# A change to a kernel

A Trainium2 kernel in raw Bass. Each change is traced through the code before it is run; then its result is given, and at the end why.

## The inputs

From the reference program:

~~~python
kernel_name = 'mk_gnn_preln_d2_gnn_r32_8db48f'
~~~

The reference program's inputs, by name, type and shape:

~~~text
x: float32 [625, 512]
src: int32 [10000]
dst: int32 [10000]
edge_type_3: int32 [10000]
node_type_3: int32 [625]
L0_gnn_W_rel: float32 [3, 512, 512]
L0_gnn_b_rel: float32 [3, 512]
L0_gnn_W_self: float32 [3, 512, 512]
L0_gnn_b_self: float32 [3, 512]
L1_gnn_W_qkv: float32 [1536, 512]
L1_gnn_b_qkv: float32 [1536]
L1_gnn_W_ff: float32 [512, 512]
L1_gnn_b_ff: float32 [512]
~~~

## The kernel

This version passes the check below. Parts that the changes do not touch are left out, as marked.

~~~python
from contextlib import ExitStack
import concourse.bass as bass
from concourse import mybir
F32 = mybir.dt.float32
F32R = mybir.dt.float32r
F16 = mybir.dt.float16
F8 = mybir.dt.float8e4
I32 = mybir.dt.int32
ALU = mybir.AluOpType
ACT = mybir.ActivationFunctionType
AX = mybir.AxisListType
P = 128
# ... lines 13 to 15 left out
def gnn_kernel(nc, x_d, src_d, dst_d, etype_d, ntype_d, wrel_d, brel_d, wself_d, bself_d,
               wqkv_d, bqkv_d, wff_d, bff_d, out_d):
    N, D = x_d.shape
    E = src_d.shape[0]
    R = wrel_d.shape[0]
    T = wself_d.shape[0]
    DK = 64
    H = D // DK
    KD = D // P
    NT = -(-N // P)
    NP = NT * P
    LAST = N - (NT - 1) * P
    EC = -(-E // P)
    ETAIL = E - (EC - 1) * P
    WIN = 32
    NW = NP // WIN
    G = 6
# ... lines 33 to 38 stand in the diff
            return ctx.enter_context(nc.sbuf_tensor(name, shape, dt))
        def sem(name):
            return ctx.enter_context(nc.semaphore(name))
        xs = sb("xs", [P, NT, D], F32)
        ident = sb("ident", [P, P], F32)
        ident16 = sb("ident16", [P, P], F16)
        b0 = sb("b0", [R + T, D], F32)
# ... lines 46 to 49 left out
        edge_keys = sb("edge_keys", [P, 2, 96], F32)
        ntype_i = sb("ntype_i", [NT, P], I32)
        ntype_f = sb("ntype_f", [NT, P], F32)
        type_mask = sb("type_mask", [P, NT, T], F32)
        mask6 = sb("mask6", [P, NT, R + T], F16)
        sel6 = sb("sel6", [P, R, R + T], F16)
        cnt6 = sb("cnt6", [R + T, NP], F32)
        bqkv_r = sb("bqkv_r", [3 * KD, P], F32)
        bqk = sb("bqk", [P, 2 * KD], F32)
# ... lines 59 to 62 left out
        win_c = sb("win_c", [NW, 4], F32)
        bounds = sb("bounds", [1, 3, 32], I32)
        bounds_f = sb("bounds_f", [1, 4, 32], F32)
# ... lines 66 to 71 stand in the diff
        denom = sb("denom", [P, NT, H], F32)
        recip = sb("recip", [P, 2, H], F32)
        norm = sb("norm", [P, 2, H], F32)
        Z_BYTES = 2 * KD * NP * 4
        W_BYTES = 2 * KD * D * 4
        RAW_BYTES = KD * D * 4
# ... lines 78 to 80 left out
        def place(name, offset, shape, dt):
            t = nc.alloc_sbuf_tensor_at(name, shape, dt, offset=arena0 + offset)
            return t
        o_z1, o_z0 = 0, Z_BYTES
        o_w = 2 * Z_BYTES
        o_raw = o_w + 2 * W_BYTES
        o_r4 = o_raw + 2 * RAW_BYTES + 2048
        o_ss = o_r4 + 4 * 4 * D * 2 * 4
        hT = place("hT", o_z1, [P, 2, KD, NP], F32R)
        zT = [place("zT_even", o_z0, [P, 2, KD, NP], F32R), place("zT_odd", o_z1, [P, 2, KD, NP], F32R)]
        h2T = place("h2T", o_z1, [P, 2, KD, NP], F32R)
        w_hl = [place(f"w_hl{i}", o_w + i * W_BYTES, [P, 2, KD, D], F32R) for i in range(2)]
        raw = [place(f"raw{i}", o_raw + i * RAW_BYTES, [P, KD, D], F32) for i in range(2)]
# ... lines 94 to 105 stand in the diff
        q_st = place("q_st", o_z0, [P, H, NP], F32R)
        k_hi = place("k_hi", o_z0 + 20480, [P, H, NP], F32R)
# ... lines 108 to 119 stand in the diff
        s_nodes = sem("s_nodes")
        s_x = sem("s_x")
        s_bias = sem("s_bias")
        s_raw = [sem("s_raw0"), sem("s_raw1")]
# ... lines 124 to 136 stand in the diff
        s_wlo = sem("s_wlo")
        s_unit = sem("s_unit")
        s_uhi = sem("s_uhi")
        s_ufree = sem("s_ufree")
        s_gemm = sem("s_gemm")
        s_acc = sem("s_acc")
        s_mc = sem("s_mc")
        s_ln = sem("s_ln")
        s_h16lo = sem("s_h16lo")
        s_mask = sem("s_mask")
        s_qk = sem("s_qk")
# ... lines 148 to 151 left out
        s_exp = sem("s_exp")
        s_tr = sem("s_tr")
# ... lines 154 to 162 left out
        s_ff = sem("s_ff")
        s_xb = sem("s_xb")
# ... lines 165 to 218 stand in the diff
            sp.wait_ge(s_fill, 3)
            for k, arr in enumerate((dst_d, etype_d, src_d)):
                k = (1, 2, 0)[k]
                sp.dma_start(edges_i[0:EC - 1, k, :],
                             arr[0:(EC - 1) * P].rearrange("(c p) -> c p", p=P)).then_inc(s_edges, 16)
                sp.dma_start(edges_i[EC - 1:EC, k, 0:ETAIL],
# ... lines 225 to 231 stand in the diff
                    w = wself_d[q].rearrange("(k p) n -> p k n", p=P)
                elif q < NWT:
# ... lines 234 to 246 left out
        def _(pool):
# ... lines 248 to 266 left out
            nc.gpsimd.tensor_copy(ident16[:], ident[:]).then_inc(s_fill, 1)
            nc.gpsimd.memset(sel6[:], 0.0).then_inc(s_fill, 1)
            nc.gpsimd.memset(mask6[:], 0.0).then_inc(s_fill, 1)
            nc.gpsimd.memset(eps_c[:], EPS).then_inc(s_fill, 1)
# ... lines 271 to 280 stand in the diff
                pool.wait_ge(s_ln, n + 1)
# ... lines 282 to 294 stand in the diff
                        pool.wait_ge(s_kcl, 2 * a + hh)
                    nc.gpsimd.tensor_copy(k_lo[other:other + 64, 2 * a + hh, :],
                                          k_lo[me:me + 64, 2 * a + hh, :].bitcast(F32)).then_inc(s_kcl, 1)
# ... lines 298 to 304 left out
        def _(act):
# ... lines 306 to 313 left out
            act.dma_start(b0[0:R, :], brel_d).then_inc(s_bias, 16)
            act.dma_start(b0[R:R + T, :], bself_d).then_inc(s_bias, 16)
            act.dma_start(bqkv_r[:], bqkv_d.rearrange("(o p) -> o p", p=P)).then_inc(s_bias, 16)
            act.dma_start(bv_rows[:], bqkv_d[2 * D:3 * D].partition_broadcast(P)).then_inc(s_bias, 16)
# ... lines 318 to 327 stand in the diff
                nc.scalar.activation(rstd[:, layer, t0:t1, 0], mv[:, layer, t0:t1, 1], ACT.Sqrt,
                                     bias=eps_c[:]).then_inc(s_std, 1)
            def store_window(w):
                act.wait_ge(s_win, w + 1)
                nc.scalar.activation(adjT[:, :, :, w * WIN:(w + 1) * WIN],
                                     banks[:, w % 2, 0:NT * R * WIN].rearrange("p (t r i) -> p t r i", t=NT, r=R),
                                     ACT.Copy).then_inc(s_adj, 1)
# ... lines 335 to 343 stand in the diff
                    return
                act.wait_ge(s_unit, number[u] + 1)
                if kind == "hT":
                    it = u[1]
                    ins = nc.scalar.activation(hT[:, 0, :, it * P:(it + 1) * P],
                                               bank(u).rearrange("p (k i) -> p k i", k=KD), ACT.Relu)
                elif kind == "h2T":
                    it = u[1]
                    ins = nc.scalar.activation(h2T[:, 0, :, it * P:(it + 1) * P],
                                               bank(u).rearrange("p (k i) -> p k i", k=KD), ACT.Relu)
                elif kind == "z":
                    _, r, dt, half = u
                    ins = nc.scalar.activation(zT[r % 2][:, 0, dt, half * HALF:(half + 1) * HALF],
                                               bank(u)[:, 0:HALF], ACT.Copy)
                elif kind == "wt":
                    _, g, kt = u
                    if u == ("wt", 0, 0):
                        act.wait_ge(s_mask, len(m_units))
                    to = wqkvT[:, 0, kt, g * D:(g + 1) * D] if g < 3 else wffT[:, 0, kt, :]
# ... lines 363 to 390 stand in the diff
                    if n_ln >= 2:
                        act.wait_ge(s_mask, n_ln - 1)
# ... lines 393 to 401 left out
                unit_part(u)
                if u[0] == "k" and u[2] == 1:
# ... lines 404 to 410 stand in the diff
            for step in attention:
                kind, n = step
# ... lines 413 to 421 stand in the diff
                    act.wait_ge(s_tr, n + 1)
                    if 4 * n + 3 >= NT * H:
                        act.wait_ge(s_pv, (4 * n + 3 - NT * H) // (2 * NT) + 1)
# ... lines 425 to 439 left out
        def _(dve):
            links = [0]
            def chain(ins):
                links[0] += 1
                ins.then_inc(s_chain, 1)
                dve.wait_ge(s_chain, links[0])
            dve.wait_ge(s_edges, 96)
            dve.wait_ge(s_fill, 11)
            nc.vector.tensor_reduce(chunk_mm[:, 0:1], edges_i[:, 1, :], AX.X, ALU.min).then_inc(s_keys, 1)
            nc.vector.tensor_reduce(chunk_mm[:, 1:2], edges_i[:, 1, :], AX.X, ALU.max).then_inc(s_keys, 1)
            nc.vector.tensor_copy(edges_f[:, 0, :], edges_i[:, 0, :]).then_inc(s_keys, 1)
            nc.vector.scalar_tensor_tensor(out=edges_f[:, 1, :], in0=edges_i[:, 2, :], scalar=float(NP),
# ... lines 452 to 457 stand in the diff
            chain(nc.vector.tensor_scalar(cover[:, 0, :], low, win_iota[:, 1:2], None, ALU.is_lt))
            chain(nc.vector.scalar_tensor_tensor(out=cover[:, 1, :], in0=high, scalar=win_iota[:, 0:1],
                                                 in1=cover[:, 0, :], op0=ALU.is_ge, op1=ALU.mult))
            chain(nc.vector.tensor_tensor_reduce(cover[:, 2, :], cover[:, 1, :], c_iota[:, 0, :], 1.0, 0.0,
                                                 ALU.mult, ALU.max, win_c[:, 1:2]))
# ... lines 463 to 469 stand in the diff
            chain(nc.vector.scalar_tensor_tensor(out=bounds_f[:, 2, 0:NW], in0=bounds_f[:, 0, 0:NW], scalar=1.0,
# ... lines 471 to 474 left out
            nc.vector.tensor_copy(bounds[:, 0, 0:NW], bounds_f[:, 0, 0:NW]).then_inc(s_keys, 1)
# ... lines 476 to 523 stand in the diff
                    nc.vector.tensor_tensor(
# ... lines 525 to 528 left out
            def unit_part(u):
# ... lines 530 to 534 left out
                if kind in ("hT", "h2T"):
                    it = u[1]
                    to = hT if kind == "hT" else h2T
# ... lines 538 to 540 left out
                    ).then_inc(s_ufree, 1)
                elif kind == "self":
                    _, t, it = u
                    m = type_mask[:, it, t:t + 1]
                    if t == 0:
                        nc.vector.tensor_scalar(self_sum[:, it, :], b, m, None, ALU.mult).then_inc(s_ufree, 1)
                    else:
                        dve.wait_ge(s_ufree, number[("self", t - 1, it)] + 1)
                        nc.vector.scalar_tensor_tensor(out=self_sum[:, it, :], in0=b, scalar=m,
                                                       in1=self_sum[:, it, :], op0=ALU.mult, op1=ALU.add
                                                       ).then_inc(s_ufree, 1)
                elif kind == "cnt":
                    half = u[1]
# ... lines 554 to 580 left out
                elif kind == "q":
                    nc.vector.engine_nop().then_inc(s_ufree, 1)
                    if u[2] == 1:
                        split_q(u[1])
                else:
                    nc.vector.engine_nop().then_inc(s_ufree, 1)
                    if u[2] == 1:
                        split_k(u[1])
            def h16_lo(it):
                dve.wait_ge(s_h16hi, it + 1)
                nc.vector.scalar_tensor_tensor(out=h16[:, 1, it, :], in0=self_sum[:, it, :], scalar=0.0,
# ... lines 592 to 628 stand in the diff
                    chain(nc.vector.tensor_tensor(self_sum[:, it, :], banks[:, it, :], self_sum[:, it, :],
# ... lines 630 to 640 left out
            for step in attention:
                kind, n = step
                if kind == "smax":
# ... lines 644 to 654 stand in the diff
                    dve.wait_ge(s_tr, n + 1)
                    if 4 * n + 3 >= NT * H:
                        dve.wait_ge(s_pv, (4 * n + 3 - NT * H) // (2 * NT) + 1)
# ... lines 658 to 683 left out
        def _(pe):
            mm = nc.tensor.matmul
            PASSES = ((0, 0), (0, 1), (1, 0))
            pe.wait_ge(s_fill, 7)
            pe.wait_ge(s_keys, 2)
            for k in range(2):
# ... lines 690 to 724 stand in the diff
                turn(w, True)
# ... lines 726 to 728 left out
                mm(banks[:, w % 2, 500:501], ident16[:], ident16[:, 0:1], start=False, stop=True,
                   skip_group_check=True).then_inc(s_win, 1)
# ... lines 731 to 733 left out
            def unit(u):
                kind = u[0]
                take_bank(u)
                b = bank(u)
# ... lines 738 to 755 stand in the diff
                    cols = slice(half * HALF, (half + 1) * HALF)
# ... lines 757 to 763 stand in the diff
                        if a < z:
                            mm(b[0:R + T, a - half * HALF:z - half * HALF], mask6[:, it, :],
                               ident16[:, a - it * P:z - it * P], start=(a == half * HALF), stop=False,
                               skip_group_check=True)
# ... lines 768 to 808 left out
                elif kind == "wt":
                    _, g, kt = u
                    q = NWT + g
                    pe.wait_ge(s_raw[q % 2], 16 * (q // 2 + 1))
                    for o in range(4):
                        ins = nc.tensor.transpose(b[:, o * P:(o + 1) * P], raw[q % 2][:, o, kt * P:(kt + 1) * P],
                                                  ident[:])
# ... lines 816 to 822 stand in the diff
                        for pw, ph in PASSES:
# ... lines 824 to 831 left out
            def gemm(to, lhs, it, weights, c0, cn, start=True):
                n = 0
                for kt in range(KD):
                    for pl, pw in PASSES:
                        ins = mm(to, lhs[:, pl, kt, it * P:(it + 1) * P], weights[:, pw, kt, c0:c0 + cn],
                                 start=(start and n == 0), stop=(n == 3 * KD - 1), skip_group_check=True)
                        n += 1
# ... lines 839 to 863 stand in the diff
                if kind == "score":
# ... lines 865 to 877 left out
                elif kind == "turn":
# ... lines 879 to 881 left out
                    for jt in range(NT):
                        s = n * NT + jt
                        f = s // 4
# ... lines 885 to 891 stand in the diff
                    it, a = divmod(n, KD)
# ... lines 893 to 925 left out
def load_bounds(eng, nc, bounds, row, nw, last):
    _, values = nc.values_load_multi_w_load_instructions(
        bounds[0:1, row, 0:nw], engines=(eng.engine,), min_val=0, max_val=last,
        skip_runtime_bounds_check_because="the vector engine clamped them")
    return values
INPUTS = ["x", "src", "dst", "edge_type_3", "node_type_3", "L0_gnn_W_rel", "L0_gnn_b_rel", "L0_gnn_W_self",
          "L0_gnn_b_self", "L1_gnn_W_qkv", "L1_gnn_b_qkv", "L1_gnn_W_ff", "L1_gnn_b_ff"]
def kernel(**inputs):
# ... lines 934 to 938 left out
    for name in INPUTS:
        a = np.ascontiguousarray(inputs[name])
        arrays[f"in_{name}_dram"] = a
        args.append(nc.dram_tensor(f"in_{name}_dram", a.shape, mybir.dt.from_np(a.dtype), kind="ExternalInput").ap())
    shape = inputs["x"].shape
    args.append(nc.dram_tensor("out_0_dram", shape, F32, kind="ExternalOutput").ap())
# ... lines 945 to 947 left out
~~~

## The check

Each version is built for the chip and then run in the instruction-level simulator with its race detector on. The run must end, and the outputs must be finite and agree with the reference within bounds. A version can fail by a data race, a semaphore race, a deadlock, NaN or inf, wrong values, a read of memory that it has not written, or a refusal by the build. The simulator fills memory that was never written with NaN and refuses most reads of bytes that still belong to an earlier tile.

## Change 1, to the kernel above

~~~diff
--- before.py
+++ after.py
@@ -33,6 +33,7 @@
     HALF = NP // 2
     NWT = R + T
     SCALE = float(DK) ** -0.5
+    NS, NPR = 3, 6
     assert (N, D, E, R, T) == (625, 512, 10000, 3, 3)
     with ExitStack() as ctx:
         def sb(name, shape, dt):
@@ -66,6 +67,7 @@
         stats = sb("stats", [P, NT, 6], F32)
         mv = sb("mv", [P, 2, NT, 2], F32)
         rstd = sb("rstd", [P, 2, NT, 2], F32)
+        shift0 = sb("shift0", [P, NT], F32)
         eps_c = sb("eps_c", [P, 1], F32)
         mask_add = sb("mask_add", [P, NT, NP], F32)
         neg_max = sb("neg_max", [P, NT, H], F32)
@@ -94,12 +96,12 @@
         h16 = place("h16", o_r4, [P, 2, NT, D], F16)
         adjT = place("adjT", o_r4 + 10240, [P, NT, R, NP], F16)
         adjT_res = place("adjT_res", o_r4 + 29440, [P, NT, R, NP], F8)
-        src_hot = place("src_hot", o_r4 + 39040, [P, G, NP], F16)
-        dst_hot = place("dst_hot", o_r4 + 46720, [P, G, R, WIN], F16)
-        iota = place("iota", o_r4 + 47872, [P, R, NP], F16)
-        mcount = place("mcount", o_r4 + 51712, [P, 2, 512], F32)
-        edges_f = place("edges_f", o_r4 + 51712, [EC, 2, P], F32)
-        mlog = place("mlog", o_r4 + 55808, [P, 2, 512], F32)
+        src_hot = place("src_hot", o_r4 + 39040, [P, 2, G, NP], F16)
+        dst_hot = place("dst_hot", o_r4 + 54400, [P, 2, G, R * WIN], F16)
+        iota = place("iota", o_r4 + 56704, [P, R, NP], F16)
+        mcount = place("mcount", o_r4 + 39040, [P, 2, 512], F32)
+        edges_f = place("edges_f", o_r4 + 60544, [EC, 2, P], F32)
+        mlog = place("mlog", o_r4 + 43136, [P, 2, 512], F32)
         self_sum = place("self_sum", o_ss, [P, NT, D], F32)
         wqkvT = place("wqkvT", o_r4, [P, 2, KD, 3 * D], F32R)
         wffT = place("wffT", o_r4 + 49152, [P, 2, KD, D], F32R)
@@ -108,12 +110,12 @@
         k_lo = place("k_lo", o_z0 + 40960, [P, H, NP], F32R)
         v_sb = place("v_sb", o_z0 + 61440, [P, NT, D], F32)
         qk_f = place("qk_f", o_ss, [P, 2, NP], F32)
-        s_sb = place("s_sb", o_r4, [P, 2, NP], F32)
-        p_sb = place("p_sb", o_r4 + 5120, [P, 4, NP], F32)
-        pT = place("pT", o_r4 + 15360, [P, NT * H, P], F32)
-        msg_f = place("msg_f", o_r4 + 35840, [P, KD, P], F32)
-        r_sb = place("r_sb", o_r4 + 37888, [P, KD, P], F32)
-        msgT = place("msgT", o_r4 + 39936, [P, 2, 2, KD, P], F32R)
+        s_sb = place("s_sb", o_r4, [P, NS, NP], F32)
+        p_sb = place("p_sb", o_r4 + 7680, [P, NPR, NP], F32)
+        pT = place("pT", o_z1, [P, NT * H, P], F32)
+        msg_f = place("msg_f", o_r4 + 23040, [P, KD, P], F32)
+        r_sb = place("r_sb", o_r4 + 25088, [P, KD, P], F32)
+        msgT = place("msgT", o_r4 + 27136, [P, 2, 2, KD, P], F32R)
         banks = ctx.enter_context(nc.psum_tensor("banks", [P, 8, 512], F32))
         s_fill = sem("s_fill")
         s_edges = sem("s_edges")
@@ -124,13 +126,16 @@
         s_keys = sem("s_keys")
         s_prep = sem("s_prep")
         s_chain = sem("s_chain")
-        s_hot = sem("s_hot")
-        s_slot = sem("s_slot")
+        s_src = [sem("s_src0"), sem("s_src1")]
+        s_dst = [sem("s_dst0"), sem("s_dst1")]
+        s_slot = [sem("s_slot0"), sem("s_slot1")]
         s_win = sem("s_win")
         s_adj = sem("s_adj")
         s_res = sem("s_res")
         s_var = sem("s_var")
+        s_norm0 = sem("s_norm0")
         s_std = sem("s_std")
+        s_y0 = sem("s_y0")
         s_y = sem("s_y")
         s_h16hi = sem("s_h16hi")
         s_whi = sem("s_whi")
@@ -165,54 +170,62 @@
         s_x1 = sem("s_x1")
         s_fin = sem("s_fin")
         s_out = [sem("s_out0"), sem("s_out1")]
-        units = []
-        side = []
-        for it in range(NT):
-            units.append(("hT", it, 0))
-        for t in range(T):
-            for it in range(NT):
-                units.append(("self", t, it))
-        assert len(units) == NW
-        n_side = len(units)
-        units += [("cnt", half, 0) for half in range(2)]
+        side = {w: [] for w in range(NW)}
+        side[1] = [("hT", 0, 0), ("hT", 1, 0)]
+        side[2] = [("hT", 2, 0), ("hT", 3, 0)]
+        side[3] = [("hT", 4, 0), ("self", 0, 0)]
+        for n in range(1, T * NT):
+            side[3 + n].append(("self", n // NT, n % NT))
         def z_units(r):
             return [("z", r, dt, half) for dt in range(KD) for half in range(2)]
-        units += z_units(0) + z_units(1) + [("gemm", 0)] + z_units(2) + [("gemm", 1)]
-        units += [("m", it, part) for it in range(NT) for part in range(2)]
-        units += [("wt", g, kt) for g in range(3) for kt in range(KD)]
-        units += [("gemm", 2), ("ln", 0), ("ln", 1), ("wt", 3, 0), ("wt", 3, 1), ("h2T", 0, 0), ("ln", 2),
-                  ("wt", 3, 2), ("wt", 3, 3), ("h2T", 1, 0), ("ln", 3), ("v", 0, 0), ("h2T", 2, 0), ("ln", 4),
-                  ("v", 1, 0), ("h2T", 3, 0), ("v", 2, 0), ("h2T", 4, 0), ("v", 3, 0), ("v", 4, 0)]
-        units += [("q", a, half) for a in range(KD) for half in range(2)]
-        units += [("k", a, half) for a in range(KD) for half in range(2)]
-        schedule = units
-        ring = [u for u in units if u[0] not in ("gemm", "ln")]
+        schedule = [("cnt", half, 0) for half in range(2)] + z_units(0) + z_units(1)
+        for it in range(NT):
+            schedule += [("gemm", 0, it), ("m", it, 0), ("m", it, 1)]
+        schedule += z_units(2)
+        wt_units = [("wt", g, kt) for g in range(3) for kt in range(KD)]
+        for it in range(NT):
+            schedule += [("gemm", 1, it)] + wt_units[3 * it:3 * it + 3]
+        for it in range(NT):
+            schedule.append(("gemm", 2, it))
+            if it >= 2:
+                schedule.append(("h2T", it - 2, 0))
+            schedule.append(("ln", it))
+            if it < KD:
+                schedule.append(("wt", 3, it))
+        schedule += [("v", 0, 0), ("v", 1, 0), ("h2T", 3, 0), ("v", 2, 0), ("h2T", 4, 0), ("v", 3, 0), ("v", 4, 0)]
+        schedule += [("k", a, half) for a in range(KD) for half in range(2)]
+        schedule += [("q", a, half) for a in range(KD) for half in range(2)]
+        ring = [u for w in range(NW) for u in side[w]] + [u for u in schedule if u[0] not in ("gemm", "ln")]
         number = {u: n for n, u in enumerate(ring)}
         def bank(u):
             return banks[:, 5 + number[u] % 3, :]
+        def used_weights(eng, q):
+            if q < T:
+                eng.wait_ge(s_unit, number[("self", q, NT - 1)] + 1)
+            else:
+                eng.wait_ge(s_gemm, q - T + 1)
         act_units = [u for u in ring if u[0] in ("hT", "z", "wt", "h2T", "q", "k")]
         act_done = {u: n + 1 for n, u in enumerate(act_units)}
         m_units = [u for u in ring if u[0] == "m"]
         def m_cols(part):
             return (0, 4 * P) if part == 0 else (4 * P, P)
         attention = []
+        LAG = 3
         for m in range(NT * H + 8):
             if m < NT * H:
                 attention += [("score", m), ("smax", m), ("exp", m)]
-            if 0 <= m - 2 < NT * H:
-                attention.append(("turn", m - 2))
-                attention += [("fill", f) for f in range(NT * NT * H // 4)
-                              if (4 * f + 3) // NT == m - 2]
+            if 0 <= m - LAG < NT * H:
+                attention.append(("turn", m - LAG))
+                attention += [("fill", f) for f in range(NT * NT * H // 4) if (4 * f + 3) // NT == m - LAG]
             if m >= 10 and (m - 10) % H == 0 and (m - 10) // H < NT:
-                attention.append(("norm", (m - 10) // H))
-                attention.append(("rb", (m - 10) // H))
-            if m >= 5 and (m - 5) % 2 == 0 and (m - 5) // 2 < NT * KD:
-                attention.append(("pv", (m - 5) // 2))
-            if m >= 12 and (m - 12) % H == 0 and (m - 12) // H < NT:
-                attention.append(("msg", (m - 12) // H))
-            if m >= 13 and (m - 13) % H == 0 and (m - 13) // H < NT:
-                attention.append(("ff", (m - 13) // H))
-                attention.append(("out", (m - 13) // H))
+                attention += [("norm", (m - 10) // H), ("rb", (m - 10) // H)]
+            if m >= LAG + 3 and (m - LAG - 3) % 2 == 0 and (m - LAG - 3) // 2 < NT * KD:
+                attention.append(("pv", (m - LAG - 3) // 2))
+            if m >= LAG + 10 and (m - LAG - 10) % H == 0:
+                attention.append(("msg", (m - LAG - 10) // H))
+            if m >= LAG + 11 and (m - LAG - 11) % H == 0:
+                attention += [("ff", (m - LAG - 11) // H), ("out", (m - LAG - 11) // H)]
+        WINDOW_CHUNKS, BOUNDS, EDGE_KEYS, MASKS, BIASES = 6, 9, 10, 14, 16
         block = ctx.enter_context(nc.Block())
         @block.sync
         def _(sp):
@@ -225,7 +238,7 @@
                              arr[(EC - 1) * P:E].rearrange("(c p) -> c p", c=1)).then_inc(s_edges, 16)
             for q in range(NWT + 4):
                 if q >= 2 and q - 2 < NWT:
-                    sp.wait_ge(s_wlo, q - 1)
+                    sp.wait_ge(s_wlo, KD * (q - 1))
                 elif q >= 2:
                     sp.wait_ge(s_unit, number[("wt", q - 2 - NWT, KD - 1)] + 1)
                 if q < T:
@@ -271,10 +284,38 @@
             pool.wait_ge(s_fill, 14)
             for r in range(R):
                 nc.gpsimd.memset(sel6[:, r, r:r + 1], 1.0).then_inc(s_fill, 1)
-            for q in range(NWT):
+            pool.wait_ge(s_keys, BOUNDS)
+            lo = load_bounds(pool, nc, bounds, 0, NW, EC)
+            hi = load_bounds(pool, nc, bounds, 1, NW, EC)
+            asked = [pool.alloc_register(name=f"asked_pool_{i}") for i in range(2)]
+            for par in range(2):
+                pool.reg_mov(asked[par], G // 2)
+            pool.wait_ge(s_keys, EDGE_KEYS)
+            def one_hots(w):
+                par = w % 2
+                with pool.Fori(lo[w], hi[w], G) as c:
+                    for k in range(G):
+                        if k % (G // 2) == 0:
+                            pool.wait_ge(s_slot[par], pool.snap(asked[par], min_val=1, max_val=1 << 20))
+                            pool.reg_add(asked[par], asked[par], G // 2)
+                        nc.gpsimd.tensor_scalar(dst_hot[:, par, k, :].rearrange("p (r i) -> p r i", r=R),
+                                                iota[:, :, w * WIN:(w + 1) * WIN],
+                                                edge_keys[:, 1, bass.ds(c + k, 1)], None, ALU.is_equal
+                                                ).then_inc(s_dst[par], 1)
+            def weights_lo(q, kt):
                 pool.wait_ge(s_whi, q + 1)
-                nc.gpsimd.tensor_tensor(w_hl[q % 2][:, 1], raw[q % 2][:], w_hl[q % 2][:, 0].bitcast(F32),
-                                        ALU.subtract).then_inc(s_wlo, 1)
+                nc.gpsimd.tensor_tensor(w_hl[q % 2][:, 1, kt], raw[q % 2][:, kt],
+                                        w_hl[q % 2][:, 0, kt].bitcast(F32), ALU.subtract).then_inc(s_wlo, 1)
+            pieces = {0: [(0, 0), (0, 1)], 1: [(0, 2), (0, 3)]}
+            for q, w0 in ((1, 2), (2, 9), (3, 14)):
+                for kt in range(KD):
+                    pieces[w0 + kt] = [(q, kt)]
+            for w in range(NW):
+                one_hots(w)
+                for q, kt in pieces.get(w, []):
+                    weights_lo(q, kt)
+            for kt in range(KD):
+                weights_lo(4, kt)
             for n, u in enumerate(m_units):
                 _, it, part = u
                 c0, cn = m_cols(part)
@@ -282,13 +323,15 @@
                 pool.wait_ge(s_ufree, number[u] + 1)
                 nc.gpsimd.tensor_tensor(mask_add[:, it, c0:c0 + cn], mask_add[:, it, c0:c0 + cn],
                                         mlog[:, n % 2, 0:cn], ALU.subtract).then_inc(s_mask, 1)
+            for kt in range(KD):
+                weights_lo(5, kt)
             for it in range(NT):
                 pool.wait_ge(s_bias, 80)
-                pool.wait_ge(s_y, NT + it + 1)
+                pool.wait_ge(s_y, it + 1)
                 nc.gpsimd.tensor_tensor(xs[:, it, :], xs[:, it, :], bff_rows[:], ALU.add).then_inc(s_xb, 1)
             pool.wait_ge(s_xb, NT)
             for a in range(KD):
-                pool.wait_ge(s_qk, 4 * KD + 4 * (a + 1))
+                pool.wait_ge(s_qk, 4 * (a + 1))
                 for hh in range(2):
                     me, other = 64 * hh, 64 - 64 * hh
                     if a or hh:
@@ -318,10 +361,8 @@
             act.dma_start(bff_rows[:], bff_d.partition_broadcast(P)).then_inc(s_bias, 16)
             def weights_hi(q):
                 act.wait_ge(s_raw[q % 2], 16 * (q // 2 + 1))
-                if q - 2 >= T:
-                    act.wait_ge(s_gemm, q - 2 - T + 1)
-                elif q >= 2:
-                    act.wait_ge(s_unit, number[("self", q - 2, NT - 1)] + 1)
+                if q >= 2:
+                    used_weights(act, q - 2)
                 nc.scalar.activation(w_hl[q % 2][:, 0], raw[q % 2][:], ACT.Copy).then_inc(s_whi, 1)
             def standard_deviation(layer, t0, t1, count):
                 act.wait_ge(s_var, count)
@@ -335,9 +376,13 @@
             weights_hi(0)
             act.wait_ge(s_fill, 19)
             standard_deviation(0, 0, NT, 1)
-            for it in range(NT):
-                act.wait_ge(s_y, it + 1)
-                nc.scalar.activation(h16[:, 0, it, :], self_sum[:, it, :], ACT.Relu).then_inc(s_h16hi, 1)
+            act.wait_ge(s_norm0, 1)
+            def rows0(it):
+                how = dict(bias=shift0[:, it:it + 1], scale=rstd[:, 0, it, 1:2])
+                nc.scalar.activation(self_sum[:, it, :], xs[:, it, :], ACT.Identity, **how).then_inc(s_y0, 1)
+                nc.scalar.activation(h16[:, 0, it, :], xs[:, it, :], ACT.Relu, **how).then_inc(s_h16hi, 1)
+            for it in range(2):
+                rows0(it)
             def unit_part(u):
                 kind = u[0]
                 if kind not in ("hT", "z", "wt", "h2T", "q", "k"):
@@ -363,28 +408,29 @@
                     ins = nc.scalar.activation(to, bank(u), ACT.Copy)
                 else:
                     _, a, half = u
-                    n = a if kind == "q" else KD + a
+                    n = a if kind == "k" else KD + a
                     if n == 0:
-                        act.wait_ge(s_keys, 14)
+                        act.wait_ge(s_keys, BIASES)
                     if n >= 2:
                         act.wait_ge(s_qk, 4 * (n - 1))
                     ins = nc.scalar.activation(qk_f[:, n % 2, half * HALF:(half + 1) * HALF], bank(u)[:, 0:HALF],
                                                ACT.Identity, bias=bqk[:, n:n + 1],
                                                scale=-SCALE if kind == "q" else 1.0)
                 ins.then_inc(s_uhi, 1)
-            w_at = {2: 1, 11: 2, 15: 3}
+            w_at = {3: 1, 8: 2, 13: 3, 18: 4}
             for w in range(NW):
                 store_window(w)
+                if w < 3:
+                    rows0(2 + w)
+                if w >= 1:
+                    for u in side[w - 1]:
+                        unit_part(u)
                 if w in w_at:
                     weights_hi(w_at[w])
-                if w >= 1:
-                    unit_part(ring[w - 1])
-            unit_part(ring[NW - 1])
-            pending = {("z", 1, 0, 0): 4, ("z", 2, 0, 0): 5}
             n_ln = 0
-            for u in schedule[n_side:]:
-                if u in pending:
-                    weights_hi(pending[u])
+            for u in schedule:
+                if u == ("z", 2, 0, 0):
+                    weights_hi(5)
                 if u[0] == "m":
                     cn = m_cols(u[2])[1]
                     act.wait_ge(s_mc, n_ln + 1)
@@ -404,7 +450,7 @@
                     a = u[1]
                     for hh in range(2):
                         me, other = 64 * hh, 64 - 64 * hh
-                        act.wait_ge(s_qk, 4 * KD + 4 * a + hh + 1)
+                        act.wait_ge(s_qk, 4 * a + hh + 1)
                         nc.scalar.activation(k_hi[other:other + 64, 2 * a + hh, :],
                                              k_hi[me:me + 64, 2 * a + hh, :].bitcast(F32), ACT.Copy
                                              ).then_inc(s_kcp, 1)
@@ -413,9 +459,9 @@
                 if kind == "exp":
                     it, h = divmod(n, H)
                     act.wait_ge(s_smax, n + 1)
-                    if n >= 4:
-                        act.wait_ge(s_tr, -(-(n - 3) * NT // 4))
-                    nc.scalar.activation(p_sb[:, n % 4, :], s_sb[:, n % 2, :], ACT.Exp, scale=-1.0,
+                    if n >= NPR:
+                        act.wait_ge(s_tr, -(-(n - NPR + 1) * NT // 4))
+                    nc.scalar.activation(p_sb[:, n % NPR, :], s_sb[:, n % NS, :], ACT.Exp, scale=-1.0,
                                          bias=neg_max[:, it, h:h + 1],
                                          accum_out=denom[:, it, h:h + 1]).then_inc(s_exp, 1)
                 elif kind == "fill" and n % 2 == 0:
@@ -452,6 +498,14 @@
                                            in1=edges_i[:, 1, :], op0=ALU.mult, op1=ALU.add).then_inc(s_keys, 1)
             dve.wait_ge(s_nodes, 32)
             nc.vector.tensor_copy(ntype_f[:], ntype_i[:]).then_inc(s_keys, 1)
+            def statistics(layer, it):
+                chain(nc.vector.bn_stats(stats[:, it, :], xs[:, it, :]))
+                return nc.vector.bn_aggr(mv[:, layer, it, :], stats[:, it, :])
+            def normalise(layer, it, to):
+                nc.vector.tensor_scalar(to, xs[:, it, :], mv[:, layer, it, 0:1], rstd[:, layer, it, 1:2],
+                                        ALU.subtract, ALU.mult).then_inc(s_y, 1)
+            dve.wait_ge(s_x, 32)
+            statistics(0, 0)
             dve.wait_ge(s_prep, 1)
             low = banks[0:NW, 2, 0:EC]
             high = banks[0:NW, 2, EC:2 * EC]
@@ -463,7 +517,9 @@
             chain(nc.vector.tensor_tensor_reduce(cover[:, 2, :], cover[:, 1, :], c_iota[:, 1, :], 1.0, 0.0,
                                                  ALU.mult, ALU.max, win_c[:, 0:1]))
             chain(nc.vector.tensor_scalar(win_c[:, 0:1], win_c[:, 0:1], -1.0, float(EC), ALU.mult, ALU.add))
-            nc.vector.tensor_scalar(win_c[:, 2:3], win_c[:, 0:1], float(EC - 1), None, ALU.min).then_inc(s_keys, 1)
+            nc.vector.tensor_scalar(win_c[:, 2:3], win_c[:, 0:1], float(EC - 1), None, ALU.min
+                                    ).then_inc(s_keys, 1)
+            statistics(0, 1)
             dve.wait_ge(s_prep, 2)
             brow = banks[0:1, 3, 0:2 * NW]
             chain(nc.vector.tensor_copy(bounds_f[:, 0:2, 0:NW], brow.rearrange("p (b w) -> p b w", b=2)))
@@ -476,48 +532,44 @@
             nc.vector.tensor_copy(bounds[:, 1, 0:NW], bounds_f[:, 2, 0:NW]).then_inc(s_keys, 1)
             nc.vector.tensor_copy(bounds[:, 2, 0:1], bounds_f[:, 3, 31:32]).then_inc(s_keys, 1)
             dve.wait_ge(s_prep, 3)
-            chain(nc.vector.tensor_copy(edge_keys[:, :, 0:EC],
-                                        banks[:, 4, 0:2 * EC].rearrange("p (k c) -> p k c", k=2)))
-            for t in range(T):
-                nc.vector.tensor_scalar(type_mask[:, :, t], banks[:, 4, 160:160 + NT], float(t), None,
-                                        ALU.is_equal).then_inc(s_keys, 1)
-            nc.vector.tensor_scalar(bqk[:, 0:KD], banks[:, 4, 176:176 + KD], -SCALE, None, ALU.mult
-                                    ).then_inc(s_keys, 1)
-            nc.vector.tensor_copy(bqk[:, KD:2 * KD], banks[:, 4, 176 + KD:176 + 2 * KD]).then_inc(s_keys, 1)
-            dve.wait_ge(s_fill, 19)
-            dve.wait_ge(s_keys, 12)
-            nc.vector.tensor_copy(mask6[:, :, R:R + T], type_mask[:]).then_inc(s_keys, 1)
-            def statistics(layer, it):
-                chain(nc.vector.bn_stats(stats[:, it, :], xs[:, it, :]))
-                return nc.vector.bn_aggr(mv[:, layer, it, :], stats[:, it, :])
-            def normalise(layer, it, to):
-                nc.vector.tensor_scalar(to, xs[:, it, :], mv[:, layer, it, 0:1], rstd[:, layer, it, 1:2],
-                                        ALU.subtract, ALU.mult).then_inc(s_y, 1)
-            dve.wait_ge(s_x, 32)
-            for it in range(NT):
+            nc.vector.tensor_copy(edge_keys[:, :, 0:EC], banks[:, 4, 0:2 * EC].rearrange("p (k c) -> p k c", k=2)
+                                  ).then_inc(s_keys, 1)
+            for it in range(2, NT):
                 ins = statistics(0, it)
             ins.then_inc(s_var, 1)
-            dve.wait_ge(s_std, 1)
-            chain(nc.vector.reciprocal(rstd[:, 0, :, 1], rstd[:, 0, :, 0]))
-            for it in range(NT):
-                normalise(0, it, self_sum[:, it, :])
+            def masks():
+                for t in range(T):
+                    nc.vector.tensor_scalar(type_mask[:, :, t], banks[:, 4, 160:160 + NT], float(t), None,
+                                            ALU.is_equal).then_inc(s_keys, 1)
+                dve.wait_ge(s_fill, 19)
+                dve.wait_ge(s_keys, MASKS - 1)
+                nc.vector.tensor_copy(mask6[:, :, R:R + T], type_mask[:]).then_inc(s_keys, 1)
+            def biases():
+                dve.wait_ge(s_prep, 4)
+                nc.vector.tensor_copy(bqk[:, 0:KD], banks[:, 4, 176 + KD:176 + 2 * KD]).then_inc(s_keys, 1)
+                nc.vector.tensor_scalar(bqk[:, KD:2 * KD], banks[:, 4, 176:176 + KD], -SCALE, None, ALU.mult
+                                        ).then_inc(s_keys, 1)
+            def factors0():
+                dve.wait_ge(s_std, 1)
+                chain(nc.vector.reciprocal(rstd[:, 0, :, 1], rstd[:, 0, :, 0]))
+                nc.vector.scalar_tensor_tensor(out=shift0[:], in0=mv[:, 0, :, 0], scalar=-1.0, in1=rstd[:, 0, :, 1],
+                                               op0=ALU.mult, op1=ALU.mult).then_inc(s_norm0, 1)
             lo = load_bounds(dve, nc, bounds, 0, NW, EC)
             hi = load_bounds(dve, nc, bounds, 1, NW, EC)
             widest = dve.value_load(bounds[0:1, 2, 0:1], min_val=1, max_val=EC)
-            asked = dve.alloc_register()
-            dve.reg_mov(asked, G // 2)
+            asked = [dve.alloc_register(name=f"asked_dve_{i}") for i in range(2)]
+            for par in range(2):
+                dve.reg_mov(asked[par], G // 2)
             def one_hots(w):
+                par = w % 2
                 with dve.Fori(lo[w], hi[w], G) as c:
                     for k in range(G):
                         if k % (G // 2) == 0:
-                            dve.wait_ge(s_slot, dve.snap(asked, min_val=1, max_val=1 << 20))
-                            dve.reg_add(asked, asked, G // 2)
-                        nc.vector.tensor_scalar(src_hot[:, k, :], iota[:, 0, :],
+                            dve.wait_ge(s_slot[par], dve.snap(asked[par], min_val=1, max_val=1 << 20))
+                            dve.reg_add(asked[par], asked[par], G // 2)
+                        nc.vector.tensor_scalar(src_hot[:, par, k, :], iota[:, 0, :],
                                                 edge_keys[:, 0, bass.ds(c + k, 1)], None, ALU.is_equal
-                                                ).then_inc(s_hot, 1)
-                        nc.vector.tensor_scalar(dst_hot[:, k, :, :], iota[:, :, w * WIN:(w + 1) * WIN],
-                                                edge_keys[:, 1, bass.ds(c + k, 1)], None, ALU.is_equal
-                                                ).then_inc(s_hot, 1)
+                                                ).then_inc(s_src[par], 1)
             def residual(w):
                 dve.wait_ge(s_adj, w + 1)
                 with dve.If(widest > EXACT16 // P):
@@ -592,37 +644,46 @@
                                                in1=h16[:, 0, it, :], op0=ALU.max, op1=ALU.subtract
                                                ).then_inc(s_h16lo, 1)
             def split_q(a):
-                f = qk_f[:, a % 2, :]
+                f = qk_f[:, (KD + a) % 2, :]
                 for hh in range(2):
                     me = 64 * hh
                     nc.vector.tensor_copy(q_st[me:me + 64, 2 * a + hh, :], f[me:me + 64]).then_inc(s_qk, 1)
                 for hh in range(2):
                     me, other = 64 * hh, 64 - 64 * hh
-                    dve.wait_ge(s_qk, 4 * a + hh + 1)
+                    dve.wait_ge(s_qk, 4 * (KD + a) + hh + 1)
                     nc.vector.tensor_tensor(q_st[other:other + 64, 2 * a + hh, :], f[me:me + 64],
                                             q_st[me:me + 64, 2 * a + hh, :].bitcast(F32), ALU.subtract
                                             ).then_inc(s_qk, 1)
             def split_k(a):
-                f = qk_f[:, (KD + a) % 2, :]
+                f = qk_f[:, a % 2, :]
                 for hh in range(2):
                     me = 64 * hh
                     nc.vector.tensor_copy(k_hi[me:me + 64, 2 * a + hh, :], f[me:me + 64]).then_inc(s_qk, 1)
                 for hh in range(2):
                     me = 64 * hh
-                    dve.wait_ge(s_qk, 4 * (KD + a) + hh + 1)
+                    dve.wait_ge(s_qk, 4 * a + hh + 1)
                     nc.vector.tensor_tensor(k_lo[me:me + 64, 2 * a + hh, :], f[me:me + 64],
                                             k_hi[me:me + 64, 2 * a + hh, :].bitcast(F32), ALU.subtract
                                             ).then_inc(s_qk, 1)
+            dve.wait_ge(s_keys, EDGE_KEYS)
+            dve.wait_ge(s_fill, 12)
             for w in range(NW):
                 one_hots(w)
+                if w == 0:
+                    factors0()
+                if w == 1:
+                    masks()
+                if w == 3:
+                    biases()
                 if w >= 1:
                     residual(w - 1)
-                    unit_part(ring[w - 1])
-                    if w - 1 < NT:
-                        h16_lo(w - 1)
+                    for u in side[w - 1]:
+                        unit_part(u)
+                        if u[0] == "hT":
+                            h16_lo(u[1])
             residual(NW - 1)
-            unit_part(ring[NW - 1])
-            for u in schedule[n_side:]:
+            assert not side[NW - 1]
+            for u in schedule:
                 if u[0] == "ln":
                     it = u[1]
                     dve.wait_ge(s_acc, it + 1)
@@ -644,11 +705,11 @@
                     it, h = divmod(n, H)
                     dve.wait_ge(s_sc, n + 1)
                     dve.wait_ge(s_mask, 2 * (it + 1))
-                    if n >= 2:
-                        dve.wait_ge(s_exp, n - 1)
+                    if n >= NS:
+                        dve.wait_ge(s_exp, n - NS + 1)
                     c = 2 * (n % 2)
                     nc.vector.tensor_tensor_reduce(
-                        s_sb[:, n % 2, :].rearrange("p (a j) -> p a j", a=2), banks[:, c:c + 2, 0:HALF],
+                        s_sb[:, n % NS, :].rearrange("p (a j) -> p a j", a=2), banks[:, c:c + 2, 0:HALF],
                         mask_add[:, it, :].rearrange("p (a j) -> p a j", a=2), 1.0, 3.0e38, ALU.add, ALU.min,
                         neg_max[:, it, h:h + 1]).then_inc(s_smax, 1)
                 elif kind == "fill" and n % 2 == 1:
@@ -690,35 +751,35 @@
                 ins = mm(banks[0:NW, 2, k * EC:(k + 1) * EC], chunk_mm[:, k:k + 1].broadcast_to([EC, NW]),
                          ident[0:EC, 0:EC], start=(k == 0), stop=True, skip_group_check=True)
             ins.then_inc(s_prep, 1)
-            pe.wait_ge(s_keys, 6)
+            pe.wait_ge(s_keys, WINDOW_CHUNKS)
             for k, col in enumerate((2, 1)):
                 ins = mm(banks[0:1, 3, k * NW:(k + 1) * NW], win_c[:, col:col + 1], ident[0:NW, 0:NW],
                          start=(k == 0), stop=True, skip_group_check=True)
             ins.then_inc(s_prep, 1)
             for k in range(2):
                 nc.tensor.transpose(banks[:, 4, k * EC:(k + 1) * EC], edges_f[:, k, :], ident[0:EC, 0:EC])
-            nc.tensor.transpose(banks[:, 4, 160:160 + NT], ntype_f[:], ident[0:NT, 0:NT])
-            pe.wait_ge(s_bias, 80)
-            nc.tensor.transpose(banks[:, 4, 176:176 + 3 * KD], bqkv_r[:], ident[0:3 * KD, 0:3 * KD]
-                                ).then_inc(s_prep, 1)
-            pe.wait_ge(s_keys, 9)
+            nc.tensor.transpose(banks[:, 4, 160:160 + NT], ntype_f[:], ident[0:NT, 0:NT]).then_inc(s_prep, 1)
+            pe.wait_ge(s_keys, BOUNDS)
             lo = load_bounds(pe, nc, bounds, 0, NW, EC)
             hi = load_bounds(pe, nc, bounds, 1, NW, EC)
             widest = pe.value_load(bounds[0:1, 2, 0:1], min_val=1, max_val=EC)
-            pe.sem_inc(s_slot, G)
-            filled = pe.alloc_register()
-            pe.reg_mov(filled, G)
+            filled = [pe.alloc_register(name=f"filled_pe_{i}") for i in range(2)]
+            for par in range(2):
+                pe.sem_inc(s_slot[par], G)
+                pe.reg_mov(filled[par], G // 2)
             def turn(w, first):
+                par = w % 2
                 for k in range(G):
                     if k % (G // 2) == 0:
-                        pe.wait_ge(s_hot, pe.snap(filled, min_val=1, max_val=1 << 20))
-                        pe.reg_add(filled, filled, G)
+                        count = pe.snap(filled[par], min_val=1, max_val=1 << 20)
+                        pe.wait_ge(s_src[par], count)
+                        pe.wait_ge(s_dst[par], count)
+                        pe.reg_add(filled[par], filled[par], G // 2)
                     for jt in range(NT):
                         ins = mm(banks[:, w % 2, jt * R * WIN:(jt + 1) * R * WIN],
-                                 src_hot[:, k, jt * P:(jt + 1) * P],
-                                 dst_hot[:, k, :, :].rearrange("p r i -> p (r i)"),
+                                 src_hot[:, par, k, jt * P:(jt + 1) * P], dst_hot[:, par, k, :],
                                  start=(first and k == 0 and jt == 0), stop=True, skip_group_check=True)
-                    ins.then_inc(s_slot, 1)
+                    ins.then_inc(s_slot[par], 1)
             def window(w):
                 if w >= 2:
                     pe.wait_ge(s_res, w - 1)
@@ -738,18 +799,19 @@
                 if kind in ("hT", "h2T"):
                     it = u[1]
                     if kind == "hT":
-                        pe.wait_ge(s_y, it + 1)
+                        pe.wait_ge(s_y0, it + 1)
                         rows = self_sum[:, it, :]
                     else:
-                        pe.wait_ge(s_y, NT + it + 1)
+                        pe.wait_ge(s_y, it + 1)
                         rows = ybuf[:, it % 2, :]
                     for kt in range(KD):
                         ins = nc.tensor.transpose(b[:, kt * P:(kt + 1) * P], rows[:, kt * P:(kt + 1) * P], ident[:])
                 elif kind == "self":
                     _, t, it = u
                     if it == 0:
-                        pe.wait_ge(s_wlo, t + 1)
-                        pe.wait_ge(s_ufree, NT)
+                        pe.wait_ge(s_wlo, KD * (t + 1))
+                    if t == 0:
+                        pe.wait_ge(s_ufree, number[("hT", it, 0)] + 1)
                     ins = gemm(b, hT, it, w_hl[t % 2], 0, D)
                 elif kind == "cnt":
                     half = u[1]
@@ -757,7 +819,7 @@
                     if half == 0:
                         pe.wait_ge(s_adj, NW)
                         pe.wait_ge(s_res, NW)
-                        pe.wait_ge(s_keys, 15)
+                        pe.wait_ge(s_keys, MASKS)
                         pe.wait_ge(s_fill, 19)
                     for it in range(NT):
                         a, z = max(it * P, half * HALF), min((it + 1) * P, (half + 1) * HALF)
@@ -816,7 +878,7 @@
                 elif kind in ("q", "k"):
                     _, a, half = u
                     o = (0 if kind == "q" else D) + a * P
-                    if u == ("q", 0, 0):
+                    if u == ("k", 0, 0):
                         pe.wait_ge(s_ufree, number[("h2T", NT - 1, 0)] + 1)
                     n = 0
                     for kt in range(KD):
@@ -839,25 +901,29 @@
                 return ins
             for w in range(NW):
                 window(w)
-                unit(ring[w])
-            for u in schedule[n_side:]:
+                for u in side[w]:
+                    unit(u)
+                if w == 1:
+                    pe.wait_ge(s_bias, 80)
+                    nc.tensor.transpose(banks[:, 4, 176:176 + 3 * KD], bqkv_r[:], ident[0:3 * KD, 0:3 * KD]
+                                        ).then_inc(s_prep, 1)
+            for u in schedule:
                 if u[0] == "ln":
                     continue
                 if u[0] != "gemm":
                     unit(u)
                     continue
-                r = u[1]
-                pe.wait_ge(s_wlo, T + r + 1)
-                pe.wait_ge(s_ufree, number[("z", r, KD - 1, 1)] + 1)
-                for it in range(NT):
-                    if r == 0:
-                        pe.wait_ge(s_ufree, number[("cnt", 1, 0)] + 1)
-                        mm(banks[:, it, :], cnt6[:, it * P:(it + 1) * P], b0[:], start=True, stop=False,
-                           skip_group_check=True)
-                    ins = gemm(banks[:, it, :], zT[r % 2], it, w_hl[(T + r) % 2], 0, D, start=False)
-                    if r == R - 1:
-                        ins.then_inc(s_acc, 1)
-                if r < R - 1:
+                _, r, it = u
+                if it == 0:
+                    pe.wait_ge(s_wlo, KD * (T + r + 1))
+                    pe.wait_ge(s_ufree, number[("z", r, KD - 1, 1)] + 1)
+                if r == 0:
+                    mm(banks[:, it, :], cnt6[:, it * P:(it + 1) * P], b0[:], start=True, stop=False,
+                       skip_group_check=True)
+                ins = gemm(banks[:, it, :], zT[r % 2], it, w_hl[(T + r) % 2], 0, D, start=False)
+                if r == R - 1:
+                    ins.then_inc(s_acc, 1)
+                elif it == NT - 1:
                     ins.then_inc(s_gemm, 1)
             for step in attention:
                 kind, n = step
@@ -885,7 +951,7 @@
                         if s % 4 == 0 and f >= 2:
                             pe.wait_ge(s_pta if f % 2 == 0 else s_ptd, f // 2)
                         ins = nc.tensor.transpose(banks[:, 5 + f % 2, (s % 4) * P:(s % 4 + 1) * P],
-                                                  p_sb[:, n % 4, jt * P:(jt + 1) * P], ident[:])
+                                                  p_sb[:, n % NPR, jt * P:(jt + 1) * P], ident[:])
                         if s % 4 == 3:
                             ins.then_inc(s_tr, 1)
                 elif kind == "pv":
~~~

### Trace

1. Hunks in diff order.
   - `NS, NPR = 3, 6` is added, along with the tile `shift0`.
   - `src_hot` and `dst_hot` get a parity dimension. `iota`, `edges_f`, `mcount` and `mlog` move.
   - `s_sb` and `p_sb` grow, `pT` moves to `o_z1`, and `msg_f`, `r_sb`, `msgT` shift.
   - `s_hot`/`s_slot` become `s_src[2]`, `s_dst[2]`, `s_slot[2]`. `s_norm0` and `s_y0` are new.
   - `side` becomes a dict per window. The schedule interleaves gemm, m and wt, and k precedes q. `LAG = 3`, and the `s_keys` counts are named.
   - SP waits for `KD * (q - 1)` on `s_wlo`.
   - Pool now builds `dst_hot` and splits the low weights into pieces by `kt`, placed between windows.
   - ACT writes the layer 0 rows itself (`rows0`), and `w_at` changes.
   - DVE splits statistics, masks, biases and factors, and builds only `src_hot`.
   - PE uses parity slots, runs the side units per window, and makes the bias transpose after window 1.

2. Arena. `src_hot` is 2·6·640·2 = 15360 bytes, 39040 to 54400. `dst_hot` is 2·6·96·2 = 2304, to 56704. `iota` is 3840, to 60544. `edges_f` is 1024, to 61568, below `o_ss - o_r4` = 65536. `mcount` (39040 to 43136) and `mlog` (43136 to 47232) lie over `src_hot`; m units come after every window in PE order, and matmuls complete in program order per the Trainium skill's TensorE page. `wqkvT` (0 to 49152) lies over `mlog`; ACT closes this with `act.wait_ge(s_mask, len(m_units))`. `pT` is 40·128·4 = 20480 bytes over `h2T`, and its first write follows `s_tr`, which follows the q and k matmuls on PE. These close.

3. `s_keys`. Counts: chunk_mm 1 and 2, edges_f 3 and 4, ntype 5, win_c 6, bounds 7 to 9, edge_keys 10, type_mask 11 to 13, mask6 14, biases 15 and 16. The constants 6, 9, 10, 14, 16 agree, and `MASKS - 1` is 13. Closed.

4. Is `ident16` written before PE's closing matmul of window 0, now that DVE waits only `s_fill` 12? The tail of the Pool fills is ident16, sel6, mask6, eps, then three sel6 writes, ending at 19, so ident16 is number 13. Pool waits `s_fill` 14 before any `one_hots`, and PE waits `s_dst`. Ordered through Pool.

5. Slots. PE adds G = 6 to each `s_slot[par]`. Producers ask 3, 6, 9; the third request needs three matmul increments, which the first half turn gives. `filled` starts at 3 and steps by 3, matching one increment per k on each of `s_src` and `s_dst`. Parity 0 serves windows 0, 2, 4 and parity 1 serves 1, 3, 5. The counts balance as long as Pool and DVE both reach each window.

6. Does Pool reach each window? Its loop is `for w in range(NW): one_hots(w)` followed by `for q, kt in pieces.get(w, []): weights_lo(q, kt)`. With `((1, 2), (2, 9), (3, 14))`, pieces holds windows 0 and 1 for q = 0, windows 2 to 5 for q = 1, 9 to 12 for q = 2 and 14 to 17 for q = 3. `weights_lo` begins with `pool.wait_ge(s_whi, q + 1)`.
   - Windows 0 and 1: needs `s_whi` 1, given by `weights_hi(0)` before ACT's loop. Passes.
   - Window 2: after `one_hots(2)`, piece (1, 0) needs `s_whi` 2.

7. Who makes `s_whi` 2? The only increment is in `weights_hi`. After `weights_hi(0)` the next call is in ACT's window loop under `w_at = {3: 1, 8: 2, 13: 3, 18: 4}`. So `weights_hi(1)` is issued in iteration w = 3, after `store_window(3)`, whose first line is `act.wait_ge(s_win, w + 1)`, that is `s_win` 4. ACT runs its stream in order, so `s_whi` 2 waits for window 3 to finish.

8. Can window 3 finish without Pool? PE's `turn(3, True)` has par = 1 and waits `pe.wait_ge(s_dst[par], count)`. `filled[1]` has moved past every group of window 1, so count is 3 more than window 1 used. Only Pool increments `s_dst[1]`, and between windows 1 and 3 it does so only in `one_hots(3)`. Pool issues that after `weights_lo(1, 0)`. So Pool waits for ACT (`s_whi` 2), ACT for PE (`s_win` 4), and PE for Pool (`s_dst[1]`). The cycle does not depend on bounds values or timing.

9. Could another path break it? An empty window 3 does not help: `turn(w, True)` is issued for the first group in any case, and the count still exceeds what window 1 supplied. The later splits are safe: `weights_hi(2)` at w = 8 precedes Pool's need after window 9, and 13 precedes 14. For q = 4 and 5 Pool waits after its windows. Only q = 1 is inverted, 2 against 3.

10. Do the engines get as far as window 2? `factors0` comes after `one_hots(0)`, needs `s_std`, and ACT gives it before `s_norm0`. `hT` 0 and 1 at PE window 1 need `s_y0` 2, made by ACT before its loop. `hT` 2 and 3 need `s_y0` 4, made by `rows0(3)` at w = 1. `hT` 3 takes a ring bank freed by DVE after `one_hots(2)`. No earlier stall.

11. Is there an earlier data race? DVE's `masks()` after `one_hots(1)` reads bank 4, columns 160 to 164. PE's bias transpose after window 1 writes bank 4, columns 176 to 187. PE waits there only for `s_bias` 80, and no printed wait orders it behind the mask reads. The Trainium skill's PSUM page says that two engines on one bank and quadrant at once collide even at disjoint columns. In time, DVE issues three short instructions right after its last one-hot, while PE still has window 1's remaining matmuls, its closing matmul and eight transposes to run. An actual overlap is unlikely, though the order is not enforced. The bytes are disjoint.

12. Remaining places. `s_qk` with k first counts 1 to 16 for k and 17 to 32 for q; `split_q` waits 4·(KD + a) + hh + 1, and `qk_f` reuse waits 4·(n - 1), all consistent. The bias columns are swapped to match n. `self_sum` written by ACT reaches DVE through PE's `s_y0` wait and `s_uhi`. The score wait lines are left out.

13. Weighing. The wait cycle of steps 6 to 8 is certain on every schedule, with Pool after window 2, ACT in `store_window(3)` and PE in window 3 all stopped. The bank 4 overlap of step 11 is only possible, and is the weaker candidate. The forecast is that the run stops in a deadlock at window 3.

Verdict before the run: it deadlocks (chance of passing: 3 in 100).

### Result

The version failed with a data race.

~~~text
PsumBankConflict: PSUM bank conflict (core 0): PE WRITE(banks) and the earlier DVE READ(banks) both use PSUM bank 4, partitions 0-31, and nothing orders them: the earlier instruction is DVE instruction #48 and engine PE is only synchronized with DVE instructions through #45.
Prior Instruction I-2253 : DVE TensorScalarPtr out=[dt.float32@type_mask_set+2:[[15, 128], [3, 5]]] in=[dt.float32@banks_set+2208:[[4096, 128], [1, 5]], 2] op0=AluOpType.is_equal reverse0=False op1=AluOpType.bypass reverse1=False apply_transpose=False is_tensor_scalar_addr=False is_scalar_tensor_tensor=False is_tensor_tensor_scan=False negate_second_output=False  update:S[s_keys]++1
Current Instruction I-4400 :  PE Matmult wait:S[s_bias]>=80 out=[dt.float32@banks_set+2224:[[4096, 128], [1, 12]]] in=[dt.float32@ident_set:[[128, 12], [1, 12]], dt.float32@bqkv_r_set:[[128, 12], [1, 128]]] start_tensor_calc=True stop_tensor_calc=True is_transpose=True tile_size=(32, 128) tile_position=(0, 0)  update:S[s_prep]++1
Prior Instruction Traceback:
  File 
~~~

## Trying a fix

Step 11 found this: DVE #48, `I-2253`, is the mask read in bank 4; PE's `I-4400`, synchronized only through #45, needs `s_keys` 13. Steps 6 to 8 give a second fault, mended too: q = 1's pieces must follow `weights_hi(1)`, so they start at window 4.

~~~diff
--- before.py
+++ after.py
@@ -308,5 +308,5 @@
                                         w_hl[q % 2][:, 0, kt].bitcast(F32), ALU.subtract).then_inc(s_wlo, 1)
             pieces = {0: [(0, 0), (0, 1)], 1: [(0, 2), (0, 3)]}
-            for q, w0 in ((1, 2), (2, 9), (3, 14)):
+            for q, w0 in ((1, 4), (2, 9), (3, 14)):
                 for kt in range(KD):
                     pieces[w0 + kt] = [(q, kt)]
@@ -906,4 +906,5 @@
                 if w == 1:
                     pe.wait_ge(s_bias, 80)
+                    pe.wait_ge(s_keys, MASKS - 1)
                     nc.tensor.transpose(banks[:, 4, 176:176 + 3 * KD], bqkv_r[:], ident[0:3 * KD, 0:3 * KD]
                                         ).then_inc(s_prep, 1)
~~~

Counts 11 to 13 cover all three mask reads; count 14 comes after DVE's own wait for 13, and 15 and 16 after `s_prep` 4. DVE reaches `masks()` without the transpose, so no new cycle arises. Pieces at windows 4 to 7 follow ACT's window 3 and precede `self` 1 in window 8. Left-out waits, and the many moved tiles whose later users the run has not reached, are the remaining risk. Chance of passing: 83 in 100.

The patched version passed the check.

The pass confirms that waiting for `s_keys` 13 orders the transpose behind the mask reads. By the printed lines it is no more order than this bank needs: count 13 is the last mask read, and the copy into `mask6` may still overlap the transpose. The piece move was not tested alone, and no run showed the hang. "so they start at window 4" is not forced: window 3 would do, as its pieces follow `one_hots(3)`, and so would `w_at` 2 for q = 1. The patched version was not run on a chip.

## Why change 1 failed

The rule is that of the Trainium skill's PSUM page: two engines must be kept apart by bank and quadrant, not by address. Before the change the bias transpose itself carried the third `s_prep` increment, and DVE waited for it before any read of bank 4.

A chip would be harmed if the write and a read coincided; how often they would is not run.

For the second fault, which no run showed, the rule is that a wait must not stand ahead of work that its own signal depends on.

The trace in hindsight. Step 11 found the pair and then set it aside: "An actual overlap is unlikely, though the order is not enforced." It weighed overlap in time, whereas the check names data races, and accesses that nothing orders suffice for one. Step 13 then ranked the cycle first because it is certain. But the transpose stands directly after window 1 and its side units, while the cycle needs window 3, so the bank conflict is met earlier on PE's own stream.

Steps 6 to 8 still hold by the printed lines, but the failing run stopped before window 3, so the hang was not seen. The patched version lacks the cycle, since Pool now asks for `s_whi` 2 only after `one_hots(4)`.

To carry over. When a change moves a PSUM access or its signal, list the other engines' reads and writes of the same bank and quadrants, at any columns, and find what orders each one. If none exists, forecast the race at that instruction, ahead of a deadlock that needs a later trip.
